# A change to a kernel

A Trainium2 kernel in raw Bass. Each change is traced through the code before it is run; then its result is given, and at the end why.

## The inputs

The reference program's inputs, by name, type and shape:

~~~text
x: float32 [32, 56, 256]
ctx_512: float32 [32, 1500, 64]
L0_xattn_Wq: float32 [2048, 256]
L0_xattn_w_kc_q: float32 [16, 128, 192]
L0_xattn_w_kc_kv: float32 [16, 128, 64]
L0_xattn_W_qr: float32 [16, 192, 64]
L0_xattn_W_kr: float32 [16, 64, 64]
L0_xattn_Wo: float32 [256, 2048]
L0_ffn_gate_weight: float32 [16, 256]
L0_ffn_expert_bias: float32 [16]
L0_ffn_gate_proj: float32 [16, 128, 256]
L0_ffn_up_proj: float32 [16, 128, 256]
L0_ffn_down_proj: float32 [16, 256, 128]
L0_ffn_shared_gate: float32 [128, 256]
L0_ffn_shared_up: float32 [128, 256]
L0_ffn_shared_down: float32 [256, 128]
L1_xattn_Wq: float32 [2048, 256]
L1_xattn_w_kc_q: float32 [16, 128, 192]
L1_xattn_w_kc_kv: float32 [16, 128, 64]
L1_xattn_W_qr: float32 [16, 192, 64]
L1_xattn_W_kr: float32 [16, 64, 64]
L1_xattn_Wo: float32 [256, 2048]
L1_ffn_gate_w: float32 [8, 256]
L1_ffn_w_up: float32 [704, 256]
L1_ffn_w_gate: float32 [704, 256]
L1_ffn_w_down: float32 [256, 704]
L1_ffn_up_A: float32 [8, 16, 256]
L1_ffn_up_B: float32 [8, 704, 16]
L1_ffn_gate_A: float32 [8, 16, 256]
L1_ffn_gate_B: float32 [8, 704, 16]
L1_ffn_down_A: float32 [8, 16, 704]
L1_ffn_down_B: float32 [8, 256, 16]
~~~

## The kernel

This version passes the check below. Parts that the changes do not touch are left out, as marked.

~~~python
from contextlib import ExitStack
import concourse.bass as bass
import numpy as np
from concourse import mybir
ALU = mybir.AluOpType
ACT = mybir.ActivationFunctionType
AX = mybir.AxisListType
F32 = mybir.dt.float32
F32R = mybir.dt.float32r
B, S, L, D = 32, 56, 1500, 256
H, HK, DC, DCQ, DR = 16, 128, 64, 192, 64
BG = 8
G = B // BG
NT = BG * S
NQ = H * S
HQ = NQ // 2
LT, LP = 12, 125
LB = L // 3
KT = D // 128
HALF = DCQ // 2
NMAX = NQ // 128
NPROB = 4
POOL_TILES, POOL_LAST = 10, 5
# ... lines 24 to 26 left out
HID = 704
MT = -(-HID // 128)
SHARE_AT = (1, 9, 11)
SMAX_PACE = (0, 0, 3, 3, 3, 3, 3, 3, 3, 0, 0, 0)
RT = NT // 112
TR = NT // RT
NEG = -3.0e38
EPS = 1e-5
WSLOT = 4
EARLY_MAX = 2
HSLOTS = (4, 6)
SPLIT_AHEAD = 2
def head_rows(t):
    return (128 * t + 127) // S
def pool_tiles(j):
    return POOL_TILES if j < BG - 1 else POOL_LAST
def pool_sums(j):
    return j * (POOL_TILES - 1)
def vector_sums(j):
    return sum(LT - pool_tiles(i) for i in range(j))
def schedule(layer):
    steps = []
    spin = [0]
    def add(kind, *key, region=None):
        steps.append((kind, key, region))
    def turn():
        spin[0] += 1
        return 3 + (spin[0] - 1) % 3
    def keys(j):
        for c in range(3):
            add("keyT", j, c, region=turn())
    def maxima(j, tiles):
        for t in tiles:
            for c in range(3):
                add("smax", j, t, c, region=turn())
# ... lines 62 to 128 left out
    for part in (0, 2, 1, 3):
# ... lines 130 to 133 left out
    for part in range(2):
# ... lines 135 to 164 left out
    else:
        add("lora", region=0)
        add("mask", region=1)
        add("tokw", region=1)
        for m in range(MT):
            for slot in range(2):
                add("gateup", m, slot, region=slot)
            if m:
                add("down", m - 1)
        add("mean", 1, region=0)
        add("down", MT - 1)
        add("var", 1, region=1)
        add("rstd", 1, 0)
        add("loradown")
        add("out")
        add("rstd", 1, 1)
    add("xsplit", 1)
    return steps
class Regions:
    def __init__(self, steps, filled, drained):
        self.full, self.empty, self.at, self.before = filled, drained, {}, {}
        used = [0] * len(filled)
        for kind, key, region in steps:
            if region is not None:
                self.before[kind, key] = (region, used[region])
                used[region] += 1
                self.at[kind, key] = (region, used[region])
        self.used = used
    def room(self, eng, kind, *key):
        r, n = self.before[kind, key]
        if n:
            eng.wait_ge(self.empty[r], n)
    def filled(self, kind, *key):
        r, n = self.at[kind, key]
        return self.full[r], n
    def drained(self, kind, *key):
        r, n = self.at[kind, key]
        return self.empty[r], n
    def signal_filled(self, kind, *key):
        return self.full[self.at[kind, key][0]], 1
    def signal_drained(self, kind, *key):
        return self.empty[self.at[kind, key][0]], 1
def rope_tables():
    def table(n, dim):
        inv = (1.0 / 10000.0 ** (np.arange(0, dim, 2, dtype=np.float32) / np.float32(dim))).astype(np.float32)
        f = np.arange(n, dtype=np.float32)[:, None] * inv[None, :]
        return np.repeat(np.sin(f), 2, axis=-1), np.repeat(np.cos(f), 2, axis=-1)
# ... lines 212 to 214 left out
    lay = lambda a: np.tile(a.T, (1, BG))
# ... lines 216 to 219 left out
def before_masks(n):
    return np.tril(np.ones((n, n), np.float32), -1).reshape(1, n * n)
def build_program(nc, a, scratch, out, x_mid):
    top = ExitStack()
    with top:
        def sb(name, shape, dt=F32, stack=top):
            return stack.enter_context(nc.sbuf_tensor(name, shape, dt))
        wide = [top.enter_context(nc.psum_tensor(f"wide{i}", [128, 2, 512], F32)) for i in range(2)]
        single = [top.enter_context(nc.psum_tensor(f"single{i}", [128, 512], F32)) for i in range(4)]
        region = wide + single
# ... lines 230 to 239 left out
        bias0 = sb("bias0", [TR, E0])
        pick = sb("pick", [32 + E0, E0], F32R)
        s_names = ["load", "setup_full", "setup_const", "setup_stored", "first_pe", "first_dve", "first_act"] + [f"setup_{kind}_{n}" for kind in ("w1", "w2", "wvo") for n in range(2)] + [f"setup_copied_{i}" for i in range(2)]
        setup_sems = {n: top.enter_context(nc.semaphore(n)) for n in s_names}
        group_names = (
            [f"filled_{i}" for i in range(6)] + [f"drained_{i}" for i in range(6)]
            + [f"ctx_loaded_{j}" for j in range(1, BG)] + [f"weights_loaded_{i}" for i in range(WSLOT)] + [f"head_loaded_{i}" for i in range(max(HSLOTS))] + [f"second_loaded_{i}" for i in range(HSLOTS[0])] + ["ffn_loaded", "next_loaded", "rope_cos", "rope_sin", "rope_done", "keyh", "keyone",
               "centred", "squared", "rstd", "normed", "qcos", "qrot", "qhigh", "mixed", "pool_sum", "dve_sum",
               "maxneg", "shift_loaded", "w_high", "w_low", "x_high", "x_low", "e_high", "e_low", "cw_high", "hid_high", "hid_low", "lora_high", "lora_low",
               "ffn_high", "ffn_low", "shared_hid", "res_half", "attn_half", "cen_half", "sq_half", "gate_up", "recip", "ctx_ready", "route_step", "routed", "gate_act",
               "hid_ready", "down_done", "acc_done", "lora_in", "tok_step",
               "tok_exp", "mask_ready", "lora_acc", "lora_z", "out_ready", "premix"])
        setup_sems["tokens_moved"] = top.enter_context(nc.semaphore("tokens_moved"))
        sems = {n: top.enter_context(nc.semaphore(n)) for n in group_names}
        nums = [s.num for s in sems.values()]
        group_range = range(min(nums), max(nums) + 1)
        setup_nums = [setup_sems[n].num for n in s_names]
        setup_range = range(min(setup_nums), max(setup_nums) + 1)
        assert len(group_range) == len(nums) and len(setup_range) == len(setup_nums)
# ... lines 259 to 261 left out
            def _(sp):
                for dst, name in ((cosk, "cosk"), (sink, "sink")):
                    sp.dma_start(dst[:].rearrange("p a b -> p (a b)"), a[name]).then_inc(load, 16)
                sp.dma_start(ident[:], a["ident"]).then_inc(load, 16)
                for dst, name in ((tie4, "tie4"), (tie8, "tie8"), (tie16, "tie16"), (bias0, "bias")):
                    src = a[name]
                    sp.dma_start(dst[:], src.broadcast_to([TR, src.shape[1]])).then_inc(load, 16)
                sp.wait_ge(load, 7 * 16)
            @block.vector
            def _(dve):
                nc.vector.memset(ones[:], 1.0)
                nc.vector.memset(mean_w[:], 1.0 / D)
                nc.vector.memset(eps[:], EPS)
                nc.vector.memset(pick[:].bitcast(F32), 0.0).then_inc(setup_sems["setup_const"], 1)
                dve.wait_ge(setup_sems["setup_const"], 1)
                dve.wait_ge(load, 7 * 16)
                for r in (0, 32):
                    nc.vector.tensor_copy(pick[r:r + E0, :], ident[r:r + E0, r:r + E0])
        nc.all_engine_barrier(sems_to_clear=setup_range)
        merge_weights(nc, a, scratch, region, setup_sems, setup_range, sb)
        for layer in range(2):
# ... lines 283 to 293 left out
    def last_of(layer, kind):
        return max(i for i, item in enumerate(items) if item[:2] == (layer, kind)) + 1
    with ExitStack() as stack:
        def raw_weights(n, where):
            shapes = dict(wqr=[DR, H, DCQ], wkr=[DR, H, DC], kckv=[128, H, DC], wo=[128, H, D], kcq=[128, H, DCQ], wq=[128, H, D])
            return {name: sb(f"{name}_raw{n}", shape, stack=where) for name, shape in shapes.items()}
# ... lines 300 to 307 left out
        def place(item):
            layer, kind, h, c = item
            if kind == "wvo":
                p = 64 * (h // (H // 2))
                return m[layer, kind][p:p + DC, h % (H // 2), :], (p, p + DC), D
            rows, width = {"w2": (HALF, 2 * DC), "w1": (128, DCQ), "w1t": (HALF, D), "wabs": (128, 2 * DC)}[kind]
            return m[layer, kind][:, c, h, :], (0, rows), width
        with nc.Block() as block:
            @block.sync
            def _(sp):
                for layer in range(2):
                    for kind in ("w2", "wvo", "w1"):
                        for name in weights_of[kind]:
                            sp.dma_start(raw[layer][name][:].rearrange("p h f -> p (h f)"), a[f"{name}{layer}"])\
                                .then_inc(sems[f"setup_{kind}_{layer}"], 16)
                stores = 0
                for layer, kind, _ in stages:
                    if kind != "w1t" and (layer, kind) != (1, "w2"):
                        for k in range(2):
                            sp.wait_ge(copied[k], (last_of(layer, kind) + 1 - k) // 2)
                        if kind == "wvo":
                            sp.dma_start(scratch["wvo"][layer], m[layer, kind][:].rearrange("p h f -> p (h f)")).then_inc(stored, 16)
                        else:
                            sp.dma_start(scratch[kind].rearrange("h p (k q) -> p k h q", k=2), m[layer, kind][:]).then_inc(stored, 16)
                        stores += 1
                sp.wait_ge(stored, 16 * stores)
            @block.tensor
            def _(pe):
                for i, (layer, kind, h, c) in enumerate(items):
                    bank = banks[i % 8]
                    if h == 0 and c == 0:
                        if kind in weights_of:
                            pe.wait_ge(sems[f"setup_{kind[:2] if kind == 'w1t' else kind}_{layer}"], 32)
                        else:
                            for k in range(2):
                                pe.wait_ge(copied[k], (i + 1 - k) // 2)
                    if i >= 8:
                        pe.wait_ge(copied[i % 2], (i - 8) // 2 + 1)
                    r = raw[layer]
                    if kind == "w2":
                        mm = pe.matmul(bank[0:HALF, 0:2 * DC], r["wqr"][:, h, c * HALF:(c + 1) * HALF],
                                       r["wkr"][:, h, :].unsqueeze(1).broadcast_to([DR, 2, DC]), start=True, stop=True)
                    elif kind == "w1":
                        mm = pe.matmul(bank[:, 0:DCQ], r["wq"][:, h, c * 128:(c + 1) * 128], r["kcq"][:, h, :], start=True, stop=True)
                    elif kind == "w1t":
                        mm = pe.matmul(bank[0:HALF, 0:D], r["kcq"][:, h, c * HALF:(c + 1) * HALF], r["wq"][:, h, :], start=True, stop=True)
                    elif kind == "wvo":
                        p = 64 * (h // (H // 2))
                        mm = pe.matmul(bank[p:p + DC, 0:D], r["kckv"][:, h, :], r["wo"][:, h, :], start=True, stop=True)
                    else:
                        for k in range(2):
                            mm = pe.matmul(bank[:, 0:2 * DC], m[1, "w1t"][:, k, h, c * 128:(c + 1) * 128], m[1, "w2"][:, k, h, :],
                                           start=(k == 0), stop=(k == 1))
                    mm.then_inc(full, 1)
            def copies(eng, k, copy):
                for i, item in enumerate(items):
                    if i % 2 == k:
                        dst, (p, q), width = place(item)
                        eng.wait_ge(full, i + 1)
                        copy(dst, banks[i % 8][p:q, 0:width]).then_inc(copied[k], 1)
            @block.scalar
            def _(act):
                copies(act, 0, lambda dst, src: nc.scalar.activation(dst, src, ACT.Copy))
            @block.vector
            def _(dve):
                copies(dve, 1, nc.vector.tensor_copy)
        nc.all_engine_barrier(sems_to_clear=sems_range)
def run_layer(nc, layer, a, scratch, x_mid, out, sems, group_range, setup_sems, setup_range, sb, stack, region, mix_acc, c):
    n = str(layer)
    def buf(name, shape, dt=F32):
        return sb(name + n, shape, dt, stack=stack)
    def split_in_place(name, shape, where=stack):
        with ExitStack() as first_use:
            values = sb(name + "_values" + n, shape, stack=first_use)
        return values, sb(name + n, shape, F32R, stack=where)
    NE = E0 if layer == 0 else E1
    HSLOT = HSLOTS[layer]
# ... lines 385 to 392 left out
    recip = buf("recip", [128, HQ])
    total = buf("total", [128, HQ])
# ... lines 395 to 403 left out
    x_n = buf("x_n", [128, KT, NT])
    x_sq = x_n
    x_res = buf("x_res", [128, KT, NT])
    x_high = buf("x_high", [128, KT, NT], F32R)
    x_low = buf("x_low", [128, KT, NT], F32R)
# ... lines 409 to 437 left out
        gate_up = buf("gate_up", [128, 2, NT])
# ... lines 439 to 488 left out
    R = Regions(steps, [sems[f"filled_{i}"] for i in range(6)], [sems[f"drained_{i}"] for i in range(6)])
    s = sems
    def first_bank(reg):
        return region[reg][:, 0, 0:NT] if reg < 2 else region[reg][:, 0:NT]
    def kdst(j):
        return j % 2
# ... lines 495 to 498 left out
        def _(sp):
            sp.dma_start(x_in[:], x_src[0]).then_inc(tokens_moved, 16)
            sp.dma_start(raw[:, 0, :, :].rearrange("p t d -> p (t d)"), a["ctx"][0]).then_inc(setup_sems["load"], 16)
            more = [(w["wvo"][:].rearrange("p h f -> p (h f)"), scratch["wvo"][layer]),
                    (w["router"][:], a[f"router{n}"].rearrange("(k p) e -> p k e", p=128))]
            if layer == 0:
                more += [(cosq[:], a["cosq"]), (sinq[:], a["sinq"])]
            for dst, src in more:
                sp.dma_start(dst, src).then_inc(setup_sems["load"], 16)
            if layer == 0:
                sp.wait_ge(tokens_moved, 16)
                sp.dma_start(x_mid[G], x_in[:]).then_inc(setup_sems["load"], 16)
            sp.wait_ge(setup_sems["load"], 16 * (1 + len(more) + (layer == 0)))
        @block.tensor
        def _(pe):
            pe.wait_ge(tokens_moved, 16)
            for k in range(KT):
                mm = pe.matmul(region[2][:, 0:NT], c["mean_w"][:], x_in[:, k, :], start=(k == 0), stop=(k == KT - 1))
            mm.then_inc(first_pe, 1)
            pe.wait_ge(first_dve, 2)
            for k in range(KT):
                mm = pe.matmul(region[5][:, 0:NT], c["mean_w"][:], x_sq[:, k, :], start=(k == 0), stop=(k == KT - 1))
            mm.then_inc(first_pe, 1)
        @block.scalar
        def _(act):
            act.wait_ge(first_pe, 2)
            nc.scalar.activation(x_std[:], region[5][:, 0:NT], ACT.Sqrt, bias=c["eps"][:, 0:1]).then_inc(first_act, 1)
            act.wait_ge(first_dve, 4)
            nc.scalar.activation(x_high[:], x_n[:], ACT.Copy).then_inc(first_act, 1)
        @block.vector
        def _(dve):
            nc.vector.memset(kones[DC:DC + 1, :].bitcast(F32), 1.0)
            dve.wait_ge(first_pe, 1)
            nc.vector.tensor_tensor(x_cen[:], x_in[:], region[2][:, 0:NT].unsqueeze(1).broadcast_to([128, KT, NT]), ALU.subtract).then_inc(first_dve, 1)
            dve.wait_ge(first_dve, 1)
            nc.vector.tensor_tensor(x_sq[:], x_cen[:], x_cen[:], ALU.mult).then_inc(first_dve, 1)
            dve.wait_ge(first_act, 1)
            nc.vector.reciprocal(x_rstd[:], x_std[:]).then_inc(first_dve, 1)
            dve.wait_ge(first_dve, 3)
            nc.vector.tensor_tensor(x_n[:], x_cen[:], x_rstd[:].unsqueeze(1).broadcast_to([128, KT, NT]), ALU.mult).then_inc(first_dve, 1)
            dve.wait_ge(first_act, 2)
            nc.vector.tensor_tensor(x_low[:], x_n[:], x_high[:].bitcast(F32), ALU.subtract)
    nc.all_engine_barrier(sems_to_clear=setup_range)
    with nc.Fori(0, G) as g:
        with nc.Block() as block:
            @block.sync
            def _(sp):
                def weights_of(i):
                    if i >= WSLOT:
                        sp.wait_ge(s["down_done"], i - WSLOT + 1)
                    sp.dma_start(wexp_in[:, i % WSLOT, :], a["experts"][i]).then_inc(s[f"weights_loaded_{i % WSLOT}"], 16)
                def head_weights(h):
                    source = scratch["w1" if layer == 0 else "wabs"][h]
                    sp.dma_start(w_in[:, h % HSLOT, :, :].rearrange("p k q -> p (k q)"), source).then_inc(s[f"head_loaded_{h % HSLOT}"], 16)
                def second_weights(h):
                    sp.dma_start(w2[:, h % HSLOT, :, :].rearrange("p k q -> p (k q)"), scratch["w2"][h]).then_inc(s[f"second_loaded_{h % HSLOT}"], 16)
                for h in range(HSLOT):
                    head_weights(h)
                sp.dma_start(raw[:, 1, :, :].rearrange("p t d -> p (t d)"), a["ctx"][BG * g + 1]).then_inc(s["ctx_loaded_1"], 16)
                if layer == 0:
                    for h in range(HSLOT):
                        second_weights(h)
                for kind, key, _ in steps:
                    if kind == ("qwide", "query")[layer] and key[0] + HSLOT < H:
                        sp.wait_ge(*R.filled(kind, key[0]))
                        head_weights(key[0] + HSLOT)
                    if kind == "query" and layer == 0 and key[0] + HSLOT < H:
                        sp.wait_ge(*R.filled("query", key[0]))
                        second_weights(key[0] + HSLOT)
                    if kind == "rope" and key[0] + 2 <= BG:
                        j = key[0] + 2
                        sp.wait_ge(s["rope_done"], key[0] + 1)
                        sem = s[f"ctx_loaded_{j}"] if j < BG else s["next_loaded"]
                        sp.dma_start(raw[:, j % 2, :, :].rearrange("p t d -> p (t d)"), a["ctx"][BG * g + j]).then_inc(sem, 16)
                    if kind == "maxT":
                        j, = key
                        sp.wait_ge(*R.drained("maxT", j))
                        sp.dma_start(qlow[DC:DC + 1, j, :].bitcast(F32), maxrow[:, j % 2, :].bitcast(F32)).then_inc(s["shift_loaded"], 16)
                    if kind == "attn":
                        sp.wait_ge(*R.filled("norm", BG - 1))
                        if layer == 0:
                            for i in range(WSLOT):
                                weights_of(i)
                        for dst, src in ffn_loads:
                            sp.dma_start(dst, src).then_inc(s["ffn_loaded"], 16)
                        sp.wait_ge(*R.drained("attn"))
                        sp.dma_start(x_in[:], x_src[g + 1]).then_inc(s["next_loaded"], 16)
                if layer == 0:
                    for i in range(WSLOT, E0 + 1):
                        weights_of(i)
                sp.wait_ge(s["out_ready"], 2)
                sp.dma_start(x_dst[g], x_res[:]).then_inc(tokens_moved, 16)
            @block.tensor
            def _(pe):
                def split_product(dst, w_hi, w_lo, x_hi, x_lo, start, stop):
                    pe.matmul(dst, w_hi, x_hi, start=start, stop=False)
                    pe.matmul(dst, w_lo, x_hi, start=False, stop=False)
                    return pe.matmul(dst, w_hi, x_lo, start=False, stop=stop)
                for kind, key, reg in steps:
                    if reg is not None:
                        R.room(pe, kind, *key)
                        acc = region[reg]
                    if kind == "mean":
                        src = (x_res, x_in)[key[0]]
                        if key[0]:
                            pe.wait_ge(s["next_loaded"], 32)
                            if layer == 1:
                                pe.wait_ge(*R.drained("gateup", MT - 1, 1))
                        for k in range(KT):
                            if not key[0]:
                                pe.wait_ge(*((s["res_half"], 1) if k == 0 else R.drained("attn")))
                            mm = pe.matmul(first_bank(reg), c["mean_w"][:], src[:, k, :], start=(k == 0), stop=(k == KT - 1))
                        mm.then_inc(*R.signal_filled(kind, *key))
                    elif kind == "var":
                        for k in range(KT):
                            pe.wait_ge(s[("sq_half", "squared")[k]], key[0] + 1)
                            mm = pe.matmul(first_bank(reg), c["mean_w"][:], x_sq[:, k, :], start=(k == 0), stop=(k == KT - 1))
                        mm.then_inc(*R.signal_filled(kind, *key))
# ... lines 617 to 742 left out
                    elif kind == "lora":
                        pe.wait_ge(s["x_low"], 1)
                        pe.wait_ge(s["ffn_low"], 2)
                        for half, name in enumerate(("upA", "gateA")):
                            for k in range(KT):
# ... lines 748 to 756 left out
                    elif kind == "mask":
                        pe.wait_ge(s["routed"], 1)
                        for slot in range(2):
                            for r in range(RT):
                                mm = pe.matmul(acc[:, slot, r * TR:(r + 1) * TR], mask_rows[:, slot, r, :],
                                               c["ident"][0:TR, 0:TR], start=True, stop=True)
                        mm.then_inc(*R.signal_filled(kind, *key))
                    elif kind == "gateup":
                        m, slot = key
                        M = min(128, HID - m * 128)
                        cols = slice(m * 128, m * 128 + M)
                        if m == 0 and slot == 0:
                            pe.wait_ge(s["ffn_low"], len(split_names))
                        elif slot == 0:
                            pe.wait_ge(*R.drained("gateup", m - 1, 1))
                        for half, (base, low) in enumerate((("up", "upB"), ("gate", "gateB"))):
                            dst = acc[0:M, half, 0:NT]
                            if slot == 0:
                                for k in range(KT):
                                    split_product(dst, w[base + "_high"][:, k, cols], w[base][:, k, cols], x_high[:, k, :], x_low[:, k, :], k == 0, False)
                            if m == 0 and half == 0:
                                pe.wait_ge(s["lora_low"], slot + 1)
                            mm = split_product(dst, w[low + "_high"][:, cols], w[low][:, cols], lora_high[:, slot, half, :], lora_low[:, slot, half, :], slot == 1, True)
                        mm.then_inc(*R.signal_filled(kind, *key))
                    elif kind == "down":
                        m, = key
                        M = min(128, HID - m * 128)
                        if m == 0:
                            pe.wait_ge(s["normed"], 1)
                        pe.wait_ge(s["hid_ready"], 2 * (m + 1))
                        for slot in range(2):
                            pe.matmul(region[3 + 2 * slot][:, 0:NT], w["downA"][0:M, m, :], hid[0:M, m % 2, slot, :],
# ... lines 789 to 802 left out
            def _(act):
                for kind, key, reg in steps:
# ... lines 805 to 869 left out
                    elif kind == "maxT":
                        j, = key
                        act.wait_ge(*R.filled(kind, *key))
                        if j >= 2:
                            act.wait_ge(s["shift_loaded"], 16 * (j - 1))
                        nc.scalar.activation(maxrow[:, j % 2, :], acc[0:NMAX, 0:128], ACT.Copy).then_inc(*R.signal_drained(kind, *key))
                    elif kind == "score":
                        j, t = key
# ... lines 878 to 885 left out
                                act.wait_ge(s["dve_sum"], vector_sums(jo) + max(1, to - pool_tiles(jo)))
                        nc.scalar.activation(prob[:, n_ % NPROB, :].rearrange("p (a b) -> p a b", a=2), acc[0:LP, :, 0:HQ], ACT.Exp)\
                            .then_inc(*R.signal_drained(kind, *key))
                    elif kind == "context":
                        j, = key
                        act.wait_ge(s["premix"], LT * (j + 1))
                        if j >= 2:
                            act.wait_ge(s["ctx_ready"], j - 1)
                        nc.scalar.activation(ctx_raw[:, j % 2, :], mix_acc[:, 0:HQ], ACT.Copy).then_inc(s["mixed"], 1)
                    elif kind == "norm":
                        j, = key
                        act.wait_ge(*R.filled(kind, *key))
                        if j:
                            act.wait_ge(s["recip"], 2 * j)
                        nc.scalar.activation(total[:], acc[:, 0:HQ], ACT.Copy).then_inc(*R.signal_drained(kind, *key))
                    elif kind == "route" and layer == 0:
                        act.wait_ge(*R.filled(kind))
                        nc.scalar.activation(rt1[:], acc[0:TR, 0, 0:RT * NE].rearrange("p (a e) -> p a e", a=RT), ACT.Exp, scale=-1.0)\
                            .then_inc(*R.signal_drained(kind))
                    elif kind == "tokw":
                        act.wait_ge(*R.drained(kind))
                        nc.scalar.activation(tok[:], tok[:], ACT.Exp).then_inc(s["tok_exp"], 1)
                    elif kind == "gateup" and layer == 0:
                        i, = key
                        act.wait_ge(*R.filled(kind, *key))
                        if i >= 2:
                            if i == 2:
                                act.wait_ge(s["shared_hid"], 1)
                            act.wait_ge(*R.drained(kind, i - 2))
                        nc.scalar.activation(gact[:, i % 2, :], acc[:, 0, 0:NT], ACT.Silu).then_inc(s["gate_act"], 1)
                        if i == 0:
                            nc.scalar.activation(shared_up[:], acc[:, 1, 0:NT], ACT.Copy).then_inc(*R.signal_drained(kind, *key))
                    elif kind == "gateup":
                        m, slot = key
                        M = min(128, HID - m * 128)
                        if slot == 0:
                            act.wait_ge(*R.filled(kind, *key))
                            gate_src = acc[0:M, 0, 0:NT]
                        else:
                            act.wait_ge(*R.drained(kind, *key))
                            gate_src = gate_up[0:M, 0, :]
                        if m:
                            act.wait_ge(s["hid_ready"], 2 * (m - 1) + slot + 1)
                        nc.scalar.activation(sact[0:M, slot, :], gate_src, ACT.Silu).then_inc(s["gate_act"], 1)
            @block.gpsimd
            def _(pool):
                for kind, key, reg in steps:
                    if kind == "wsplit":
                        h, = key
                        w_slot = w_low[:, h % HSLOT, :, :]
                        pool.wait_ge(s["w_high"], h + 1)
                        nc.gpsimd.tensor_tensor(w_slot, w_in[:, h % HSLOT, :, :], w_high[:, h % HSLOT, :, :].bitcast(F32), ALU.subtract).then_inc(s["w_low"], 1)
                    elif kind == "xsplit" and layer == 0 and key[0] == 0:
                        pool.wait_ge(s["x_high"], 1)
                        nc.gpsimd.tensor_tensor(x_low[:], x_n[:], x_high[:].bitcast(F32), ALU.subtract).then_inc(s["x_low"], 1)
                    elif kind == "esplit":
                        i, = key
                        w_slot = wexp_low[:, i % WSLOT, :]
                        pool.wait_ge(s["e_high"], i + 1)
                        nc.gpsimd.tensor_tensor(w_slot, wexp_in[:, i % WSLOT, :], wexp_high[:, i % WSLOT, :].bitcast(F32), ALU.subtract).then_inc(s["e_low"], 1)
                    elif kind == "gateup" and layer == 0 and key[0] == 0:
                        pool.wait_ge(s["gate_act"], 1)
                        pool.wait_ge(*R.drained(kind, 0))
                        nc.gpsimd.tensor_tensor(hid[:, 0, :], gact[:, 0, :], shared_up[:], ALU.mult).then_inc(s["shared_hid"], 1)
                    elif kind == "hidden" and key[0] == 0:
                        pool.wait_ge(s["hid_high"], 1)
                        nc.gpsimd.tensor_tensor(hid_low[:, 0, :], hid[:, 0, :], hid_high[:, 0, :].bitcast(F32), ALU.subtract).then_inc(s["hid_low"], 1)
                    elif kind == "attn" and layer == 1:
                        for i, name in enumerate(split_names):
                            pool.wait_ge(s["ffn_high"], i + 1)
                            nc.gpsimd.tensor_tensor(w[name][:], w[name + "_in"][:], w[name + "_high"][:].bitcast(F32), ALU.subtract)\
                                .then_inc(s["ffn_low"], 1)
                    elif kind == "rotate":
                        j, = key
                        if j:
                            pool.wait_ge(s["rope_done"], j)
                        if 1 <= j:
                            pool.wait_ge(s[f"ctx_loaded_{j}"], 16)
                        r = raw[:, j % 2, :, :]
                        hd = DC // 2
                        nc.gpsimd.tensor_tensor(rope_s[:, :, 0:hd], r[:, :, hd:DC], c["sink"][:, :, 0:hd], ALU.mult).then_inc(s["rope_sin"], 1)
                        nc.gpsimd.tensor_tensor(rope_s[:, :, hd:DC], r[:, :, 0:hd], c["sink"][:, :, hd:DC], ALU.mult).then_inc(s["rope_sin"], 1)
                    elif kind == "qwide":
# ... lines 969 to 990 left out
                    elif kind == "gateup" and layer == 1 and key[1] == 1:
                        m, _ = key
                        M = min(128, HID - m * 128)
# ... lines 994 to 999 left out
            def _(dve):
                V = nc.vector
                forks = [0]
                def then(ins):
                    forks[0] += 1
                    ins.then_inc(s["route_step"], 1)
                    dve.wait_ge(s["route_step"], forks[0])
                def ranks(v, groups, width, tie, dst):
                    shape = [TR, groups, width, width]
                    gt = cmp1[:, 0:groups * width * width].rearrange("p (g a b) -> p g a b", g=groups, a=width)
                    eq = cmp2[:, 0:groups * width * width].rearrange("p (g a b) -> p g a b", g=groups, a=width)
                    other = v.unsqueeze(2).broadcast_to(shape)
                    own = v.unsqueeze(3).broadcast_to(shape)
                    V.tensor_tensor(gt, other, own, ALU.is_gt)
                    then(V.tensor_tensor(eq, other, own, ALU.is_equal))
                    flat_eq = cmp2[:, 0:groups * width * width].rearrange("p (g x) -> p g x", g=groups)
                    then(V.tensor_tensor(flat_eq, flat_eq, tie[:].unsqueeze(1).broadcast_to([TR, groups, width * width]), ALU.mult))
                    then(V.tensor_tensor(gt, gt, eq, ALU.add))
                    then(V.tensor_reduce(dst, gt, AX.X, ALU.add))
                for kind, key, reg in steps:
# ... lines 1020 to 1033 left out
                    elif kind == "mean":
                        src = (x_res, x_in)[key[0]]
                        dve.wait_ge(*R.filled(kind, *key))
                        if key[0]:
                            dve.wait_ge(s["normed"], 1)
                            dve.wait_ge(s["x_low"], 1)
                        for k in range(KT):
                            last = k == KT - 1
                            V.tensor_tensor(x_cen[:, k, :], src[:, k, :], first_bank(reg), ALU.subtract)\
                                .then_inc(*(R.signal_drained(kind, *key) if last else (s["cen_half"], 1)))
                            dve.wait_ge(*(R.drained(kind, *key) if last else (s["cen_half"], key[0] + 1)))
                            V.tensor_tensor(x_sq[:, k, :], x_cen[:, k, :], x_cen[:, k, :], ALU.mult).then_inc(s[("sq_half", "squared")[k]], 1)
                    elif kind == "rstd":
                        which, part = key
                        cols = slice(part * NT // 2, (part + 1) * NT // 2)
                        if part == 0:
                            dve.wait_ge(*R.drained("var", which))
                        V.reciprocal(x_rstd[:, cols], x_std[:, cols]).then_inc(s["rstd"], 1)
                        if part:
                            dve.wait_ge(s["rstd"], 2 * (which + 1))
                            if which == 0:
                                dve.wait_ge(*R.filled("query", H - 1))
                            V.tensor_tensor(x_n[:], x_cen[:], x_rstd[:].unsqueeze(1).broadcast_to([128, KT, NT]), ALU.mult).then_inc(s["normed"], 1)
                    elif kind == "keyT":
                        j, b = key
                        cols = slice(b * LB, (b + 1) * LB)
                        dve.wait_ge(s["keyh"], 3 * j + b + 1)
                        V.tensor_tensor(kparts[DC:2 * DC, kdst(j), cols], acc[0:DC, 0:LB], kparts[0:DC, kdst(j), cols].bitcast(F32), ALU.subtract)\
                            .then_inc(*R.signal_drained(kind, *key))
                    elif kind == "xsplit":
                        if layer == 1 or key[0] == 1:
                            dve.wait_ge(s["x_high"], key[0] + 1)
                            V.tensor_tensor(x_low[:], x_n[:], x_high[:].bitcast(F32), ALU.subtract).then_inc(s["x_low"], 1)
                    elif kind == "cwT":
                        dve.wait_ge(s["cw_high"], 1)
                        V.tensor_tensor(cwT[32:32 + E0, :], acc[0:E0, 0:NT], cwT[0:E0, :].bitcast(F32), ALU.subtract).then_inc(*R.signal_drained(kind))
                    elif kind == "hidden":
                        i, = key
                        if i == 0:
                            continue
                        dve.wait_ge(s["hid_high"], i + 1)
                        V.tensor_tensor(hid_low[:, i % 2, :], hid[:, i % 2, :], hid_high[:, i % 2, :].bitcast(F32), ALU.subtract).then_inc(s["hid_low"], 1)
                    elif kind == "qwide":
                        h, = key
# ... lines 1078 to 1081 left out
                        V.tensor_tensor(qa[:, h % 2, :, :], src, cosq[:], ALU.mult).then_inc(s["qcos"], 1)
                        V.tensor_tensor(qb[:, h % 2, :, :], src, sinq[:], ALU.mult).then_inc(*R.signal_drained(kind, *key))
                    elif kind == "query":
                        h, = key
# ... lines 1086 to 1088 left out
                        V.tensor_tensor(qlow[0:DC, :, cols], src.rearrange("p (j s) -> p j s", j=BG), qhigh[0:DC, :, cols].bitcast(F32), ALU.subtract)\
                            .then_inc(*R.signal_drained(kind, *key))
                    elif kind == "smax":
                        j, t, b = key
# ... lines 1093 to 1101 left out
                    elif kind == "mix":
                        j, t = key
                        if t > pool_tiles(j):
# ... lines 1105 to 1107 left out
                            if t == pool_tiles(j) + 1:
                                if j:
                                    dve.wait_ge(*R.filled("norm", j - 1))
                                first_in = prob[:, (n_ - 1) % NPROB, :]
                            else:
                                dve.wait_ge(s["dve_sum"], vector_sums(j) + t - pool_tiles(j) - 1)
                                first_in = dst
                            V.tensor_tensor(dst, first_in, prob[:, n_ % NPROB, :], ALU.add).then_inc(s["dve_sum"], 1)
                    elif kind == "context":
                        j, = key
                        dve.wait_ge(s["dve_sum"], vector_sums(j + 1) - 1)
                        dve.wait_ge(s["pool_sum"], pool_sums(j) + pool_tiles(j) - 1)
                        V.tensor_tensor(sum_dve[:], sum_dve[:], sum_pool[:, j % 2, :], ALU.add).then_inc(s["dve_sum"], 1)
                    elif kind == "share":
                        j, part = key
                        if part == 0:
                            dve.wait_ge(*R.drained("norm", j))
                            if j:
                                dve.wait_ge(s["ctx_ready"], j)
                        if j == BG - 1 and part >= 2:
                            cols = slice((part - 2) * HQ // 2, (part - 1) * HQ // 2)
                            dve.wait_ge(s["recip"], 2 * j + part - 1)
                            dve.wait_ge(s["mixed"], BG)
                            V.tensor_tensor(ctx_n[:, j, cols], ctx_raw[:, j % 2, cols], recip[:, cols], ALU.mult).then_inc(s["ctx_ready"], 1)
                        elif part < 2:
                            cols = slice(part * HQ // 2, (part + 1) * HQ // 2)
                            V.reciprocal(recip[:, cols], total[:, cols]).then_inc(s["recip"], 1)
                        else:
                            dve.wait_ge(s["recip"], 2 * (j + 1))
                            dve.wait_ge(s["mixed"], j + 1)
                            V.tensor_tensor(ctx_n[:, j, :], ctx_raw[:, j % 2, :], recip[:], ALU.mult).then_inc(s["ctx_ready"], 1)
                    elif kind == "attn":
                        dve.wait_ge(s["attn_half"], 1)
                        dve.wait_ge(tokens_moved, 16 * (g + 1))
                        V.tensor_tensor(x_res[:, 0, :], acc[:, 0, 0:NT], x_in[:, 0, :], ALU.add).then_inc(s["res_half"], 1)
                        dve.wait_ge(*R.filled(kind, *key))
                        V.tensor_tensor(x_res[:, 1, :], acc[:, 1, 0:NT], x_in[:, 1, :], ALU.add).then_inc(*R.signal_drained(kind, *key))
                    elif kind == "route" and layer == 0:
                        then(V.memset(cwT[:].bitcast(F32), 0.0))
# ... lines 1147 to 1170 left out
                        V.tensor_scalar(cw[:], rt4[:], 2.5, None, ALU.mult).then_inc(s["routed"], 1)
# ... lines 1172 to 1181 left out
                        V.tensor_reduce(tokw[:], tokm[:], AX.X, ALU.add).then_inc(s["routed"], 1)
# ... lines 1183 to 1195 left out
                    elif kind == "mask":
# ... lines 1197 to 1199 left out
                        for slot, chosen in enumerate((maskT[:, 0, :], mask_diff[:])):
                            for half in range(2):
                                V.scalar_tensor_tensor(out=lora_in[:, slot, half, :], in0=region[0][:, half, 0:NT], scalar=2.0,
                                                       in1=chosen, op0=ALU.mult, op1=ALU.mult)\
                                    .then_inc(*(R.signal_drained("lora") if half and slot else (s["lora_in"], 1)))
                        for slot in range(2):
                            dve.wait_ge(s["lora_high"], slot + 1)
                            V.tensor_tensor(lora_low[:, slot, :, :], lora_in[:, slot, :, :], lora_high[:, slot, :, :].bitcast(F32), ALU.subtract)\
                                .then_inc(s["lora_low"], 1)
                    elif kind == "gateup" and layer == 0:
                        i, = key
                        dve.wait_ge(s["gate_act"], i + 1)
                    elif kind == "weight":
                        i, = key
                        up = region[i % 2][:, 1, 0:NT]
                        dve.wait_ge(*R.filled(kind, *key))
                        V.tensor_tensor(gact[:, i % 2, :], gact[:, i % 2, :], acc[:, 0:NT], ALU.mult).then_inc(*R.signal_drained(kind, *key))
                        dve.wait_ge(*R.drained(kind, *key))
                        if i >= 2:
                            dve.wait_ge(s["down_done"], i - 1)
                        V.tensor_tensor(hid[:, i % 2, :], gact[:, i % 2, :], up, ALU.mult).then_inc(*R.signal_drained("gateup", i))
                    elif kind == "gateup":
                        m, slot = key
                        M = min(128, HID - m * 128)
                        if slot == 0:
                            dve.wait_ge(s["gate_act"], 2 * m + 1)
                            V.tensor_tensor(sact[0:M, 0, :], sact[0:M, 0, :], acc[0:M, 1, 0:NT], ALU.mult)\
                                .then_inc(*R.signal_drained(kind, *key))
                            dve.wait_ge(*R.drained(kind, *key))
                        else:
                            dve.wait_ge(*R.filled(kind, *key))
                            if m:
                                dve.wait_ge(s["hid_ready"], 2 * m)
                            V.tensor_copy(gate_up[0:M, :, :], region[0][0:M, :, 0:NT]).then_inc(s["gate_up"], 1)
                            dve.wait_ge(s["gate_up"], 2 * m + 1)
                            V.tensor_tensor(gate_up[0:M, :, :], gate_up[0:M, :, :], acc[0:M, :, 0:NT], ALU.add)\
                                .then_inc(*R.signal_drained(kind, *key))
                            dve.wait_ge(s["gate_act"], 2 * m + 2)
                            V.tensor_tensor(sact[0:M, 1, :], sact[0:M, 1, :], gate_up[0:M, 1, :], ALU.mult).then_inc(s["gate_up"], 1)
                            dve.wait_ge(s["gate_up"], 2 * m + 2)
                        if m >= 2:
                            dve.wait_ge(s["down_done"], m - 1)
                        V.tensor_tensor(hid[0:M, m % 2, slot, :], sact[0:M, slot, :], tokc[0:M, slot, :], ALU.mult)\
                            .then_inc(s["hid_ready"], 1)
                    elif kind == "loradown":
                        dve.wait_ge(s["down_done"], MT)
                        for slot in range(2):
                            V.scalar_tensor_tensor(out=lora_z[:, slot, :], in0=region[3 + 2 * slot][:, 0:NT], scalar=2.0,
                                                   in1=maskT[:, slot, :], op0=ALU.mult, op1=ALU.mult).then_inc(s["lora_z"], 1)
                    elif kind == "out":
                        dve.wait_ge(s["down_done"], E0 + 1 if layer == 0 else MT + 1)
                        for q in range(KT):
                            V.tensor_tensor(x_res[:, q, :], region[(2, (5, 4)[layer])[q]][:, 0:NT], x_res[:, q, :], ALU.add)\
# ... lines 1253 to 1256 left out
        def _(sp):
            sp.wait_ge(tokens_moved, 16 * (G + 1))
    nc.all_engine_barrier(sems_to_clear=range(tokens_moved.num, tokens_moved.num + 1))
def kernel(**inputs):
    import concourse.bacc as bacc
    from concourse.bass_utils import run_bass_kernel_spmd
    def arr(x):
        return np.ascontiguousarray(np.asarray(x))
# ... lines 1265 to 1283 left out
    def expert(gate, up, down):
        parts = [m.T.reshape(KT, 128, I0).transpose(1, 0, 2).reshape(128, KT * I0) for m in (gate, up)]
        return np.concatenate(parts + [down.T], axis=1)
# ... lines 1287 to 1299 left out
    for name, v in d.items():
        arrays["in_" + name] = np.ascontiguousarray(v)
        aps[name] = nc.dram_tensor("in_" + name, v.shape, mybir.dt.from_np(v.dtype), kind="ExternalInput").ap()
    out = nc.dram_tensor("out_x", [G, 128, KT, NT], F32, kind="ExternalOutput").ap()
    x_mid = nc.dram_tensor("x_mid", [G + 1, 128, KT, NT], F32).ap()
    scratch = {name: nc.dram_tensor(name + "_merged", shape, F32).ap() for name, shape in (
# ... lines 1306 to 1311 left out
~~~

## The check

Each version is built for the chip and then run in the instruction-level simulator with its race detector on. The run must end, and the outputs must be finite and agree with the reference within bounds. A version can fail by a data race, a semaphore race, a deadlock, NaN or inf, wrong values, a read of memory that it has not written, or a refusal by the build. The simulator fills memory that was never written with NaN and refuses most reads of bytes that still belong to an earlier tile.

## Change 1, to the kernel above

~~~diff
--- before.py
+++ after.py
@@ -174,8 +174,8 @@
         add("mean", 1, region=0)
         add("down", MT - 1)
         add("var", 1, region=1)
+        add("loradown")
         add("rstd", 1, 0)
-        add("loradown")
         add("out")
         add("rstd", 1, 1)
     add("xsplit", 1)
@@ -246,7 +246,7 @@
             + [f"ctx_loaded_{j}" for j in range(1, BG)] + [f"weights_loaded_{i}" for i in range(WSLOT)] + [f"head_loaded_{i}" for i in range(max(HSLOTS))] + [f"second_loaded_{i}" for i in range(HSLOTS[0])] + ["ffn_loaded", "next_loaded", "rope_cos", "rope_sin", "rope_done", "keyh", "keyone",
                "centred", "squared", "rstd", "normed", "qcos", "qrot", "qhigh", "mixed", "pool_sum", "dve_sum",
                "maxneg", "shift_loaded", "w_high", "w_low", "x_high", "x_low", "e_high", "e_low", "cw_high", "hid_high", "hid_low", "lora_high", "lora_low",
-               "ffn_high", "ffn_low", "shared_hid", "res_half", "attn_half", "cen_half", "sq_half", "gate_up", "recip", "ctx_ready", "route_step", "routed", "gate_act",
+               "ffn_high", "ffn_low", "shared_hid", "res_half", "attn_half", "cen_half", "sq_half", "gate_up", "gate_copied", "recip", "ctx_ready", "route_step", "routed", "gate_act",
                "hid_ready", "down_done", "acc_done", "lora_in", "tok_step",
                "tok_exp", "mask_ready", "lora_acc", "lora_z", "out_ready", "premix"])
         setup_sems["tokens_moved"] = top.enter_context(nc.semaphore("tokens_moved"))
@@ -603,7 +603,7 @@
                         if key[0]:
                             pe.wait_ge(s["next_loaded"], 32)
                             if layer == 1:
-                                pe.wait_ge(*R.drained("gateup", MT - 1, 1))
+                                pe.wait_ge(s["gate_copied"], MT)
                         for k in range(KT):
                             if not key[0]:
                                 pe.wait_ge(*((s["res_half"], 1) if k == 0 else R.drained("attn")))
@@ -768,7 +768,7 @@
                         if m == 0 and slot == 0:
                             pe.wait_ge(s["ffn_low"], len(split_names))
                         elif slot == 0:
-                            pe.wait_ge(*R.drained("gateup", m - 1, 1))
+                            pe.wait_ge(s["gate_copied"], m)
                         for half, (base, low) in enumerate((("up", "upB"), ("gate", "gateB"))):
                             dst = acc[0:M, half, 0:NT]
                             if slot == 0:
@@ -892,7 +892,7 @@
                         if j >= 2:
                             act.wait_ge(s["ctx_ready"], j - 1)
                         nc.scalar.activation(ctx_raw[:, j % 2, :], mix_acc[:, 0:HQ], ACT.Copy).then_inc(s["mixed"], 1)
-                    elif kind == "norm":
+                    elif kind == "norm" and key[0] < BG - 1:
                         j, = key
                         act.wait_ge(*R.filled(kind, *key))
                         if j:
@@ -921,12 +921,17 @@
                         if slot == 0:
                             act.wait_ge(*R.filled(kind, *key))
                             gate_src = acc[0:M, 0, 0:NT]
+                            if m:
+                                act.wait_ge(s["hid_ready"], 2 * m)
+                                act.wait_ge(s["gate_act"], 2 * m)
                         else:
                             act.wait_ge(*R.drained(kind, *key))
                             gate_src = gate_up[0:M, 0, :]
                         if m:
                             act.wait_ge(s["hid_ready"], 2 * (m - 1) + slot + 1)
                         nc.scalar.activation(sact[0:M, slot, :], gate_src, ACT.Silu).then_inc(s["gate_act"], 1)
+                        if slot == 0:
+                            nc.scalar.activation(gate_up[0:M, :, :], acc[0:M, :, 0:NT], ACT.Copy).then_inc(s["gate_copied"], 1)
             @block.gpsimd
             def _(pool):
                 for kind, key, reg in steps:
@@ -935,9 +940,6 @@
                         w_slot = w_low[:, h % HSLOT, :, :]
                         pool.wait_ge(s["w_high"], h + 1)
                         nc.gpsimd.tensor_tensor(w_slot, w_in[:, h % HSLOT, :, :], w_high[:, h % HSLOT, :, :].bitcast(F32), ALU.subtract).then_inc(s["w_low"], 1)
-                    elif kind == "xsplit" and layer == 0 and key[0] == 0:
-                        pool.wait_ge(s["x_high"], 1)
-                        nc.gpsimd.tensor_tensor(x_low[:], x_n[:], x_high[:].bitcast(F32), ALU.subtract).then_inc(s["x_low"], 1)
                     elif kind == "esplit":
                         i, = key
                         w_slot = wexp_low[:, i % WSLOT, :]
@@ -1061,9 +1063,8 @@
                         V.tensor_tensor(kparts[DC:2 * DC, kdst(j), cols], acc[0:DC, 0:LB], kparts[0:DC, kdst(j), cols].bitcast(F32), ALU.subtract)\
                             .then_inc(*R.signal_drained(kind, *key))
                     elif kind == "xsplit":
-                        if layer == 1 or key[0] == 1:
-                            dve.wait_ge(s["x_high"], key[0] + 1)
-                            V.tensor_tensor(x_low[:], x_n[:], x_high[:].bitcast(F32), ALU.subtract).then_inc(s["x_low"], 1)
+                        dve.wait_ge(s["x_high"], key[0] + 1)
+                        V.tensor_tensor(x_low[:], x_n[:], x_high[:].bitcast(F32), ALU.subtract).then_inc(s["x_low"], 1)
                     elif kind == "cwT":
                         dve.wait_ge(s["cw_high"], 1)
                         V.tensor_tensor(cwT[32:32 + E0, :], acc[0:E0, 0:NT], cwT[0:E0, :].bitcast(F32), ALU.subtract).then_inc(*R.signal_drained(kind))
@@ -1121,17 +1122,19 @@
                     elif kind == "share":
                         j, part = key
                         if part == 0:
-                            dve.wait_ge(*R.drained("norm", j))
+                            dve.wait_ge(*(R.drained if j < BG - 1 else R.filled)("norm", j))
                             if j:
                                 dve.wait_ge(s["ctx_ready"], j)
                         if j == BG - 1 and part >= 2:
                             cols = slice((part - 2) * HQ // 2, (part - 1) * HQ // 2)
-                            dve.wait_ge(s["recip"], 2 * j + part - 1)
+                            dve.wait_ge(*((s["recip"], 2 * j + 1) if part == 2 else R.drained("norm", j)))
                             dve.wait_ge(s["mixed"], BG)
                             V.tensor_tensor(ctx_n[:, j, cols], ctx_raw[:, j % 2, cols], recip[:, cols], ALU.mult).then_inc(s["ctx_ready"], 1)
                         elif part < 2:
                             cols = slice(part * HQ // 2, (part + 1) * HQ // 2)
-                            V.reciprocal(recip[:, cols], total[:, cols]).then_inc(s["recip"], 1)
+                            sums = total if j < BG - 1 else region[R.at["norm", (j,)][0]]
+                            V.reciprocal(recip[:, cols], sums[:, cols])\
+                                .then_inc(*(R.signal_drained("norm", j) if j == BG - 1 and part else (s["recip"], 1)))
                         else:
                             dve.wait_ge(s["recip"], 2 * (j + 1))
                             dve.wait_ge(s["mixed"], j + 1)
@@ -1223,20 +1226,17 @@
                         M = min(128, HID - m * 128)
                         if slot == 0:
                             dve.wait_ge(s["gate_act"], 2 * m + 1)
+                            dve.wait_ge(s["gate_copied"], m + 1)
                             V.tensor_tensor(sact[0:M, 0, :], sact[0:M, 0, :], acc[0:M, 1, 0:NT], ALU.mult)\
                                 .then_inc(*R.signal_drained(kind, *key))
                             dve.wait_ge(*R.drained(kind, *key))
                         else:
                             dve.wait_ge(*R.filled(kind, *key))
-                            if m:
-                                dve.wait_ge(s["hid_ready"], 2 * m)
-                            V.tensor_copy(gate_up[0:M, :, :], region[0][0:M, :, 0:NT]).then_inc(s["gate_up"], 1)
-                            dve.wait_ge(s["gate_up"], 2 * m + 1)
                             V.tensor_tensor(gate_up[0:M, :, :], gate_up[0:M, :, :], acc[0:M, :, 0:NT], ALU.add)\
                                 .then_inc(*R.signal_drained(kind, *key))
                             dve.wait_ge(s["gate_act"], 2 * m + 2)
                             V.tensor_tensor(sact[0:M, 1, :], sact[0:M, 1, :], gate_up[0:M, 1, :], ALU.mult).then_inc(s["gate_up"], 1)
-                            dve.wait_ge(s["gate_up"], 2 * m + 2)
+                            dve.wait_ge(s["gate_up"], m + 1)
                         if m >= 2:
                             dve.wait_ge(s["down_done"], m - 1)
                         V.tensor_tensor(hid[0:M, m % 2, slot, :], sact[0:M, slot, :], tokc[0:M, slot, :], ALU.mult)\
~~~

### Trace

1. The hunks in order.
 - `schedule`, layer 1: `loradown` now precedes `rstd 1,0`.
 - `group_names`: adds the semaphore `gate_copied`.
 - PE `mean 1` and PE `gateup` slot 0: the wait on `drained("gateup", m-1, 1)` becomes a wait on `gate_copied`.
 - ACT `norm`: skipped for j = 7.
 - ACT `gateup` slot 0, layer 1: two new waits for m > 0, and a Copy of `acc` into `gate_up` after the Silu.
 - Pool: the layer 0 `xsplit 0` is removed. DVE: `xsplit` is now unconditional.
 - DVE `share`: for j = 7 the reciprocal reads the norm region in PSUM, and its second half signals the region's drain.
 - DVE `gateup`: the `tensor_copy` and its waits are removed, slot 0 waits on `gate_copied`, and `gate_up` counts one per m.

2. Swap of `loradown` and `rstd 1,0`. On DVE, `loradown` waits `down_done >= MT`, raised by PE at `down 5`. The step `rstd 1,0` waits `drained("var", 1)`. Both PE producers come earlier in the list than either consumer, and the `rstd` step carries no region. Could `rstd` counts shift? `rstd 1,1` waits `rstd >= 4`, and part 0 still precedes part 1 with `out` between. `lora_z` simply comes earlier. No cycle arises.

3. Semaphore supply. Setup holds 7 + 6 + 2 = 15, and the group holds 33 indexed ones plus roughly 65 named ones. One more stays far below 256 (the Trainium skill overview gives 256 per NeuronCore). It is inside `group_names`, so `group_range` covers it and the contiguity assert still counts it.

4. `gate_up` written by ACT, first trip m = 0. ACT waits `filled(gateup 0,0)`, runs Silu into `sact[0]` (gate_act 1), then copies `acc[0:128, :, 0:448]` into `gate_up` (gate_copied 1). Shapes agree at [128, 2, 448]. ACT may read PSUM and write SBUF. DVE slot 0 waits `gate_act 1` and `gate_copied 1` before reading `acc[:, 1]`. Do ACT and DVE collide in region 0's banks? The PSUM page says any two engines on one bank and quadrant collide, reads included; the wait on `gate_copied, m + 1` puts the DVE read after the ACT read, so that closes.

5. DVE slot 1, m = 0. It waits `filled(gateup 0,1)`, then `gate_up = gate_up + acc`, with one PSUM input. Who wrote `gate_up`? ACT's copy, already awaited on DVE in slot 0. The add signals `drained(gateup 0,1)`; ACT waits on that before Silu of `gate_up[:, 0]` (gate_act 2). DVE waits `gate_act 2`, multiplies `sact[1]` by `gate_up[:, 1]`, raises `gate_up` to 1 and waits `gate_up >= 1`. The new count `m + 1` matches one increment per trip. The hid multiply makes hid_ready 2.

6. Middle trip, m = 3. May ACT overwrite `gate_up` while trip 2's users still read it? ACT waits `hid_ready >= 6`, which is DVE's trip 2 slot 1 product, issued after `gate_up >= 3`, so the add and the multiply are complete. Its own Silu read is covered by `gate_act >= 6`. The same waits cover `sact[0]`, whose older threshold 2·2+1 = 5 is weaker. The removed DVE wait `hid_ready 2m` guarded the DVE copy, which has gone.

7. PE reuse of region 0. `gateup 3,0` takes `R.room`, which needs the drain of `gateup 2,0`, signalled by the DVE multiply that itself followed gate_copied 3. The explicit wait `gate_copied >= 3` agrees. All three readers of region 0 (Silu, Copy, DVE multiply) are finished: Silu precedes the copy on ACT's queue, and DVE also waited on its gate_act. Region 1 keeps `R.room` through the add's drain. The old wait on slot 1 existed because DVE copied region 0 inside slot 1.

8. Last trip and `mean 1`. With m = 5, M = 704 − 640 = 64, and all slices use `0:M`. `mean 1` in region 0 waits `gate_copied >= 6` and room after `gateup 5,0`. Its source is `x_in`, covered by `next_loaded 32`. DVE's `mean` work follows its own slot 1 work in queue order, so `x_cen` and `x_sq` are written no earlier relative to DVE than before.

9. Deadlock in the gateup chain. ACT at m,0 waits hid_ready 2m from DVE m−1,1; that DVE work needs gate_act 2m (ACT, earlier), room-free PE output of m−1, and down_done m−2, raised by PE `down m−3`, which is issued before `gateup m−1`. PE `gateup m,0` waits gate_copied m, produced by ACT at m−1,0. PE `down m−1` follows `gateup m` and waits hid_ready 2m, which does not need `gateup m`. Every edge points to earlier work, so nothing turns round.

10. Norm for j = 7. ACT no longer copies into `total`. DVE `share 7,0` waits `filled("norm", 7)` and `ctx_ready 7`, then takes `reciprocal(recip[:, 0:224], sums[:, 0:224])`. `sums` is `region[R.at["norm", (7,)][0]]`; the key tuple matches `add(kind, *key)`. Is it 2-D? ACT's former copy `acc[:, 0:HQ]` into the 2-D `total` requires a single bank, so yes. HQ = 448 fits the bank, and DVE may read fp32 PSUM.

11. Counts for j = 7. Part 0 raises `recip` from 14 to 15; part 1 raises the drain, not `recip`. Part 2 waits 2·7+1 = 15, part 3 waits `drained("norm", 7)`. Both meet exactly. Printed waits on `recip` elsewhere are ACT's 2j for j ≤ 6 and DVE's 2(j+1) = 14 at most. The region's drain count still gets one increment for the norm.

12. Can the later drain block PE? It now needs DVE to reach `share 7,1` instead of ACT to reach `norm 7`. A cycle would need PE work in that region after norm 7, with that work or something behind it in PE's queue awaited, directly or through another engine, before DVE reaches that share. Those lines of `schedule` are left out. The share itself needs `filled` and `ctx_ready 7`, and part 2, which line 129 puts before part 1, needs `recip` 15 and `mixed` 8, all from earlier work, so no printed edge closes a loop.

13. `recip` reuse at j = 7: the last reader is the `ctx_n[6]` product, and `ctx_ready 7` covers it. Part 0's PSUM read precedes part 1's on the same DVE queue; the vector page says a held next op starts after the pipeline empties, and both ops here share start quadrants. Part 1 is the longer-lasting reader and carries the drain; the printed `qwide` pair signals in the same manner.

14. `xsplit 0` in layer 0. DVE now waits `x_high >= 1` and writes `x_low`, incrementing it to 1 as Pool did; `xsplit 1` makes 2. The input `x_n` comes from DVE at `rstd 0,1` after `filled("query", H − 1)`, so PE reads of the old `x_low` are over. DVE reads `x_n` ordered by `x_high`, whose ACT producer must follow `normed`. `mean 1` still waits `x_low 1` before overwriting `x_n`. ACT's `xsplit` lines are left out; layer 1 prints the same DVE form. No Pool wait printed depends on the removed block.

15. Weighing. No printed line gives a race, a wrong count or an illegal operand. The riskiest new access is ACT's write of `gate_up` at m > 0, closed by `act.wait_ge(s["hid_ready"], 2 * m)` with `gate_act 2m`. The residue is the unseen placement of the region reuse after norm 7 and any unseen user of `gate_up` counts. The forecast is a pass.

Verdict before the run: it passes the check (chance of passing: 85 in 100).

### Result

The version passed the check.

## Why change 1 passed

A near version failed with a data race:

~~~text
PsumBankConflict: PSUM bank conflict (core 0): DVE READ(wide0) and the earlier Activation READ(wide0) both use PSUM bank 1, partitions 0-31, and nothing orders them: the earlier instruction is Activation instruction #1355 and engine DVE is only synchronized with Activation instructions through #1354.
Prior Instruction I-8400 : ACT Activation out=[dt.float32@gate_up1_set:[[896, 128], [1, 896]]] in=[dt.float32@wide0_set:[[1024, 128], [512, 2], [1, 448]], 0, 1, 0] func=ActivationFunctionType.Copy  update:S[gate_copied]++1
[cut]
~~~

From that version to this one:

~~~diff
--- before.py
+++ after.py
@@ -1227,4 +1227,5 @@
                         if slot == 0:
                             dve.wait_ge(s["gate_act"], 2 * m + 1)
+                            dve.wait_ge(s["gate_copied"], m + 1)
                             V.tensor_tensor(sact[0:M, 0, :], sact[0:M, 0, :], acc[0:M, 1, 0:NT], ALU.mult)\
                                 .then_inc(*R.signal_drained(kind, *key))
@@ -1232,5 +1233,4 @@
                         else:
                             dve.wait_ge(*R.filled(kind, *key))
-                            dve.wait_ge(s["gate_copied"], m + 1)
                             V.tensor_tensor(gate_up[0:M, :, :], gate_up[0:M, :, :], acc[0:M, :, 0:NT], ALU.add)\
                                 .then_inc(*R.signal_drained(kind, *key))
~~~

The easiest place to break is region 0's second bank in the layer 1 `gateup`. After the Silu, ACT now runs a Copy of `acc[0:M, :, 0:NT]` into `gate_up`, which reads both banks of `wide0`. DVE's slot 0 multiply reads `acc[0:M, 1, 0:NT]`, the second bank. `dve.wait_ge(s["gate_act"], 2 * m + 1)` covers only the Silu, the ACT instruction before the Copy. `dve.wait_ge(s["gate_copied"], m + 1)`, placed before the multiply, orders it after the Copy.

The near version had that wait only in the slot 1 branch, after the multiply. Its message names this: a DVE READ of `wide0` and the Activation READ by the Copy that updates `gate_copied` share bank 1, and DVE "is only synchronized with Activation instructions through #1354", one short of #1355. The part of the message shown gives no DVE instruction id; the slot 0 multiply is the only printed DVE read of `wide0` between the wait on the Silu and the near version's wait on `gate_copied`.

The rule comes from the message and from the PSUM page: two engines on one bank and quadrant collide, reads against reads included. By that page the chip raises `PSUM_COLLISION` where the two accesses overlap in time, and colliding reads mostly return wrong data; not run.

Moving the wait up still guards the slot 1 add, which follows on the same DVE queue.

The trace in hindsight. The forecast was right. Step 4 decided it: it asked whether ACT and DVE collide in region 0's banks and closed that with `gate_copied, m + 1`, the line the near version had in the wrong place.

Step 3 miscounts: `group_names` held 54 named semaphores before the change, not roughly 65; its conclusion stands. Step 13 leans on the held rule where it does not apply: by the vector page a shared start quadrant is no reason for an instruction to be held, so only the queue order that the step also names is left.

Steps 12 and 14 rested partly on left-out lines: the placement of work after `norm` 7 in `schedule`, and ACT's `xsplit`. The result settles both for the check, together with the doubt about unseen users of `gate_up` counts.

To carry over. When an engine gains a second read of a PSUM bank after an already signalled one, check that the other engine's next access to that bank, even a read, is ordered after the new instruction, as by a wait on its semaphore, and not only after the earlier one.
